# Type-routed expert MLP residual with gating, followed by a reaction-diffusion residual

A Trainium2 kernel in Tile, and a series of changes to it. Each change is traced through the code, then its result is given.

`order_batches` sorts the 128 batches by type into padded groups of four slots and leaves the group table in `tab` and the gather rows in `gidx`. The main loop walks the items: two shared MLPs for row block 0, 36 expert groups, then 30 shared items for row blocks 1 to 15. Each has eight steps, and `down` runs `LAG` = 2 steps behind `up`. TensorE multiplies float32r high and low parts made by ScalarE, VectorE and GpSimd, and `evacuate` sends expert results to the DRAM tile `eo_d` and shared results to `sh` or `yb`. `gate` computes the three softmax weights once, `load_out` gathers expert rows by `gidx`, and `diffuse` applies the stencil and stores the output. Work tiles rotate through tags such as `t4` (18 slots), `t2` (8) and `yb` (3), and Tile supplies every semaphore wait, most of them from tracked dependencies between tile accesses.

## The reference

~~~python
import numpy as np
import jax
import jax.numpy as jnp
def _softmax(x, axis=-1):
    return jax.nn.softmax(x, axis=axis)
def _gelu(x):
    return jax.nn.gelu(x, approximate=True)
def _silu(x):
    return jax.nn.silu(x)
def _sigmoid(x):
    return jax.nn.sigmoid(x)
def _layernorm(x, axis=-1, eps=1e-05):
    m = jnp.mean(x, axis=axis, keepdims=True)
    v = jnp.var(x, axis=axis, keepdims=True)
    return (x - m) / jnp.sqrt(v + eps)
def _scatter_add(tgt, idx, src, axis=0):
    return tgt.at[idx].add(src)
def _segment_sum(src, seg, n):
    return jax.ops.segment_sum(src, seg, n)
kernel_name = 'mk_cond_resid_d2_seqx_r4_6b2098'
def setup_inputs(seed: int=0):
    np.random.seed(seed)
    _w = jnp.asarray
    def _rec_inputs():
        import jax
        import jax.numpy as jnp
        _rk = jax.random.key(seed)
        x = -0.0003929 + 0.9999 * jax.random.normal(jax.random.fold_in(_rk, 1), (128, 64, 256), jnp.float32)
        _lenS = 64 - jax.random.randint(jax.random.fold_in(_rk, 7), (128,), 0, max(1, 64 // 4) + 1, jnp.int32)
        _lenS2 = 64 - jax.random.randint(jax.random.fold_in(_rk, 8), (128,), 0, max(1, 64 // 4) + 1, jnp.int32)
        itok_B_0_2 = jax.random.randint(jax.random.fold_in(_rk, 11), (128,), 0, 3, jnp.int32)
        condB_zX = jax.random.uniform(jax.random.fold_in(_rk, 12), (128,), jnp.float32, 0.0, 0.983423)
        condB_zY = jax.random.uniform(jax.random.fold_in(_rk, 13), (128,), jnp.float32, 0.0, 0.979075)
        condB_zR = jax.random.uniform(jax.random.fold_in(_rk, 14), (128,), jnp.float32, 0.0, 0.9968)
        return (x, itok_B_0_2, condB_zX, condB_zY, condB_zR)
    x, itok_B_0_2, condB_zX, condB_zY, condB_zR = _rec_inputs()
    def _L0_cond_setup():
        import jax, jax.numpy as jnp
        import numpy as np
        B, S, D, F, E = (8, 512, 256, 1024, 5)
        def _dense(x, wi_, wo_):
            return jax.nn.relu(x @ wi_) @ wo_
        key = jax.random.key(seed)
        ks = jax.random.split(key, 9)
        sc = 0.02
        return {'hidden_states': jax.random.normal(ks[0], (B, S, D), jnp.float32), 'type_label': jax.random.randint(ks[1], (B,), 0, E, jnp.int32), 'wi': jax.random.normal(ks[2], (E, D, F), jnp.float32) * sc, 'wo': jax.random.normal(ks[3], (E, F, D), jnp.float32) * sc, 'swi': jax.random.normal(ks[4], (2, D, F), jnp.float32) * sc, 'swo': jax.random.normal(ks[5], (2, F, D), jnp.float32) * sc, 'g1': jax.random.normal(ks[6], (3 * D, D), jnp.float32) * sc, 'g2': jax.random.normal(ks[7], (D, 3), jnp.float32) * sc}
    _L0_cond_all = _L0_cond_setup()
    _L0_cond_in = {k: v for k, v in _L0_cond_all.items() if k in ('wi', 'wo', 'swi', 'swo', 'g1', 'g2')}
    del _L0_cond_all
    def _L1_cond_setup():
        import jax, jax.numpy as jnp
        import numpy as np
        key = jax.random.key(seed)
        k1, k2, k3, k4 = jax.random.split(key, 4)
        B, H, W = (64, 256, 256)
        return {'y': jax.random.uniform(k1, (B, H, W), dtype=jnp.float32), 'zX': jax.random.uniform(k2, (B, 1), dtype=jnp.float32), 'zY': jax.random.uniform(k3, (B, 1), dtype=jnp.float32), 'zR': jax.random.uniform(k4, (B, 1), dtype=jnp.float32), 'dx': 1, 'dy': 1}
    _L1_cond_all = _L1_cond_setup()
    _L1_cond_in = {k: v for k, v in _L1_cond_all.items() if k in ()}
    del _L1_cond_all
    return {'x': x, 'itok_B_0_2': itok_B_0_2, 'condB_zX': condB_zX, 'condB_zY': condB_zY, 'condB_zR': condB_zR, 'L0_cond_wi': _L0_cond_in['wi'], 'L0_cond_wo': _L0_cond_in['wo'], 'L0_cond_swi': _L0_cond_in['swi'], 'L0_cond_swo': _L0_cond_in['swo'], 'L0_cond_g1': _L0_cond_in['g1'], 'L0_cond_g2': _L0_cond_in['g2']}
def reference(x, itok_B_0_2, condB_zX, condB_zY, condB_zR, L0_cond_wi, L0_cond_wo, L0_cond_swi, L0_cond_swo, L0_cond_g1, L0_cond_g2):
    import jax
    import jax.numpy as jnp
    def _L0_cond_ref(hidden_states, type_label, wi, wo, swi, swo, g1, g2):
        import jax, jax.numpy as jnp
        import numpy as np
        B, S, D, F, E = (8, 512, 256, 1024, 5)
        def _dense(x, wi_, wo_):
            return jax.nn.relu(x @ wi_) @ wo_
        x = hidden_states
        s0 = _dense(x, swi[0], swo[0])
        s1 = _dense(x, swi[1], swo[1])
        wi_sel = wi[type_label]
        wo_sel = wo[type_label]
        h = jax.nn.relu(jnp.einsum('bsd,bdf->bsf', x, wi_sel))
        eo = jnp.einsum('bsf,bfd->bsd', h, wo_sel)
        gate_in = jnp.concatenate([eo[:, 0], s0[:, 0], s1[:, 0]], axis=-1)
        w = jax.nn.softmax(jax.nn.relu(gate_in @ g1) @ g2, axis=-1)
        w = w[:, :, None, None]
        return eo * w[:, 0] + s0 * w[:, 1] + s1 * w[:, 2]
    def _L1_cond_ref(y, zX, zY, zR, dx, dy):
        import jax, jax.numpy as jnp
        import numpy as np
        yp_x = jnp.pad(y, ((0, 0), (0, 0), (1, 1)), mode='reflect')
        lap_x = (yp_x[:, :, :-2] - 2.0 * y + yp_x[:, :, 2:]) / (dx * dx)
        yp_y = jnp.pad(y, ((0, 0), (1, 1), (0, 0)), mode='reflect')
        lap_y = (yp_y[:, :-2, :] - 2.0 * y + yp_y[:, 2:, :]) / (dy * dy)
        du_dt = zX[:, :, None] * lap_x + zY[:, :, None] * lap_y + zR[:, :, None] * y * (1.0 - y)
        return du_dt
    x = x + _L0_cond_ref(x, itok_B_0_2, L0_cond_wi, L0_cond_wo, L0_cond_swi, L0_cond_swo, L0_cond_g1, L0_cond_g2)
    x = x + _L1_cond_ref(x, condB_zX[:, None], condB_zY[:, None], condB_zR[:, None], 1, 1)
    return x
_drawn_inputs = setup_inputs
def setup_inputs(seed=0):
    import zlib
    import numpy as np
    out = dict(_drawn_inputs(seed))
    spreads = {}
    factors = {'L0_cond_g1': 8.0, 'L0_cond_g2': 8.0}
    for name, (base, spread) in spreads.items():
        noise = np.random.default_rng([zlib.crc32(name.encode()), seed]).standard_normal(out[name].shape)
        drawn = base * np.exp(spread * noise) if base else spread * noise
        out[name] = jnp.asarray(drawn.astype(out[name].dtype))
    for name, factor in factors.items():
        out[name] = (out[name] * factor).astype(out[name].dtype)
    return out
~~~

## The kernel

This version passes the check below.

~~~python
from contextlib import ExitStack
import concourse.bass as bass
import concourse.tile as tile
from concourse import mybir
from concourse._compat import with_exitstack
from concourse.masks import make_identity
F32 = mybir.dt.float32
F32R = mybir.dt.float32r
I32 = mybir.dt.int32
AF = mybir.ActivationFunctionType
ALU = mybir.AluOpType
AX = mybir.AxisListType
SP = mybir.EngineType.SP
P = 128
B, S, D, F = 128, 64, 256, 1024
NE = 5
NF = F // P
NB = 4
NG = B // NB + NE - 1
NSLOT = NG * NB
ST = 4
NT = S // ST
LAG = 2
@with_exitstack
def cond_resid_kernel(ctx: ExitStack, tc: tile.TileContext, xg, xs, xn, itok, z, we, ws, g1, g2, out):
    nc = tc.nc
    const = ctx.enter_context(tc.tile_pool(name="const", bufs=1))
    wpool = ctx.enter_context(tc.tile_pool(name="wpool", bufs=1))
    pool4 = ctx.enter_context(tc.tile_pool(name="pool4", bufs=18))
    pool2 = ctx.enter_context(tc.tile_pool(name="pool2", bufs=8))
    hpool = ctx.enter_context(tc.tile_pool(name="hpool", bufs=4))
    opool = ctx.enter_context(tc.tile_pool(name="opool", bufs=2))
    pup = ctx.enter_context(tc.tile_pool(name="pup", bufs=3, space=bass.MemoryType.PSUM))
    pacc = ctx.enter_context(tc.tile_pool(name="pacc", bufs=4, space=bass.MemoryType.PSUM))
    pms = ctx.enter_context(tc.tile_pool(name="pms", bufs=1, space=bass.MemoryType.PSUM))
    dram = ctx.enter_context(tc.tile_pool(name="dram", bufs=1, space=bass.MemoryType.DRAM))
    eo_d = dram.tile([NSLOT * NT, ST * D], F32, name="eo_d")
    wsp = [[wpool.tile([P, 2, 512], F32R, name=f"ws{e}_{f}") for f in range(NF)] for e in range(2)]
    wsr = {}
    def load_ws(e, f, eng):
        r = pool2.tile([P, 512], F32, tag="t2", name=f"wsr{e}_{f}")
        eng.dma_start(r, ws[e, :, f, :])
        wsr[e, f] = r
    def split(dst_hi, dst_lo, src, lo_eng):
        nc.scalar.activation(dst_hi, src, AF.Copy)
        lo_eng.tensor_tensor(dst_lo, src, dst_hi.bitcast(F32), ALU.subtract)
    def split_ws(e, f):
        r = wsr.pop((e, f))
        split(wsp[e][f][:, 0, :], wsp[e][f][:, 1, :], r, nc.vector)
    xsraw, xsp = {}, {}
    def load_xs(t):
        r = pool4.tile([P, 2, ST * B], F32, tag="t4", name=f"xsr{t}")
        for k in range(2):
            nc.sync.dma_start(r[:, k, :], xs[t, :, k, :])
        xsraw[t] = r
        xsp[t] = (
            pool4.tile([P, 2, ST * B], F32R, tag="t4", name=f"xsh{t}"),
            pool4.tile([P, 2, ST * B], F32R, tag="t4", name=f"xsl{t}"),
        )
    def split_xs(t, k, lo_eng):
        hi, lo = xsp[t]
        split(hi[:, k, :], lo[:, k, :], xsraw[t][:, k, :], lo_eng)
    load_xs(0)
    for f in range(4):
        load_ws(0, f, nc.scalar)
    it_i = const.tile([P, 1], I32, name="it_i")
    nc.gpsimd.dma_start(it_i, itok)
    zt = const.tile([P, 3], F32, name="zt")
    nc.gpsimd.dma_start(zt, z)
    split_xs(0, 0, nc.vector)
    split_ws(0, 0)
    split_xs(0, 1, nc.vector)
    split_ws(0, 1)
    g1t = opool.tile([P, 6, D], F32, tag="yb", bufs=3, name="g1t")
    g2t = const.tile([P, 2, 3], F32, name="g2t")
    ident = const.tile([P, P], F32, name="ident")
    tab = const.tile([1, NG, 8], I32, name="tab")
    gidx = const.tile([P, NT], I32, name="gidx")
    def order_batches():
        make_identity(nc, ident)
        tri = const.tile([P, P], F32, name="tri")
        nc.gpsimd.memset(tri, 1.0)
        nc.gpsimd.affine_select(
            out=tri, in_=tri, compare_op=ALU.is_gt, fill=0.0, base=0, pattern=[[1, P]], channel_multiplier=-1
        )
        ones = const.tile([P, P], F32, name="ones")
        nc.gpsimd.memset(ones, 1.0)
        io_i = const.tile([P, NSLOT], I32, name="io_i")
        nc.gpsimd.iota(io_i, pattern=[[1, NSLOT]], base=0, channel_multiplier=0)
        io = const.tile([P, NSLOT], F32, name="io")
        nc.vector.tensor_copy(io, io_i)
        bc_i = const.tile([P, 1], I32, name="bc_i")
        nc.gpsimd.iota(bc_i, pattern=[[0, 1]], base=0, channel_multiplier=1)
        bc = const.tile([P, 1], F32, name="bc")
        nc.vector.tensor_copy(bc, bc_i)
        it = const.tile([P, 1], F32, name="it")
        nc.vector.tensor_copy(it, it_i)
        nc.vector.tensor_scalar(it, it, 0.0, float(NE - 1), ALU.max, ALU.min)
        oh = const.tile([P, NE], F32, name="oh")
        nc.vector.tensor_scalar(oh, io[:, :NE], it, None, ALU.is_equal)
        pm = pms.tile([P, 512], F32, tag="ms", name="pm_cnt")
        nc.tensor.matmul(pm[:, 0:NE], lhsT=tri, rhs=oh, start=True, stop=True)
        rank = const.tile([P, NE], F32, name="rank")
        nc.vector.tensor_copy(rank, pm[:, 0:NE])
        pm2 = pms.tile([P, 512], F32, tag="ms", name="pm_tot")
        nc.tensor.matmul(pm2[:, 0:NE], lhsT=ones, rhs=oh, start=True, stop=True)
        cnt = const.tile([P, NE], I32, name="cnt")
        nc.vector.tensor_scalar(cnt, pm2[:, 0:NE], float(NB - 1), None, ALU.add)
        nc.vector.tensor_scalar(cnt, cnt, -NB, None, ALU.bitwise_and)
        pad = const.tile([P, NE], F32, name="pad")
        nc.vector.tensor_copy(pad, cnt)
        base = const.tile([P, NE], F32, name="base")
        nc.vector.memset(base, 0.0)
        for e in range(1, NE):
            nc.vector.tensor_add(base[:, e : e + 1], base[:, e - 1 : e], pad[:, e - 1 : e])
        nc.vector.tensor_add(rank, rank, base)
        nc.vector.tensor_mul(rank, rank, oh)
        slot = const.tile([P, 1], F32, name="slot")
        nc.vector.tensor_reduce(slot, rank, AX.X, ALU.add)
        gf = const.tile([P, NT], F32, name="gf")
        slot16 = const.tile([P, 1], F32, name="slot16")
        nc.vector.tensor_scalar(slot16, slot, float(NT), None, ALU.mult)
        nc.vector.tensor_scalar(gf, io[:, :NT], slot16, None, ALU.add)
        nc.vector.tensor_copy(gidx, gf)
        own = const.tile([P, NSLOT], F32, name="own")
        nc.vector.tensor_scalar(own, io, slot, None, ALU.is_equal)
        pm3 = pms.tile([P, 512], F32, tag="ms", name="pm_perm")
        nc.tensor.matmul(pm3[0:1, 0:NSLOT], lhsT=bc, rhs=own, start=True, stop=True)
        nc.vector.memset(tab, 0)
        nc.vector.tensor_copy(tab[:, :, 0:NB], pm3[0:1, 0:NSLOT].rearrange("p (g j) -> p g j", j=NB))
        ge = const.tile([1, NG], F32, name="ge")
        gt = const.tile([1, NG], F32, name="gt")
        first = io[0:1, :].rearrange("p (g j) -> p g j", j=NB)[:, :, 0:1].rearrange("p g j -> p (g j)")
        nc.vector.tensor_scalar(ge, first, base[0:1, 1:2], None, ALU.is_ge)
        for e in range(2, NE):
            nc.vector.tensor_scalar(gt, first, base[0:1, e : e + 1], None, ALU.is_ge)
            nc.vector.tensor_add(ge, ge, gt)
        nc.vector.tensor_copy(tab[:, :, NB : NB + 1].rearrange("p g j -> p (g j)"), ge)
    graw, gw, gxr, gx = {}, {}, {}, {}
    def load_group(g):
        skip = "the table's entries are bounded on the chip"
        _, vals = nc.values_load_multi_w_load_instructions(
            tab[0:1, g, 0:NB], engines=(SP,), min_val=0, max_val=B - 1, skip_runtime_bounds_check_because=skip
        )
        ev = nc.values_load(
            tab[0:1, g, NB : NB + 1], engines=(SP,), min_val=0, max_val=NE - 1, skip_runtime_bounds_check_because=skip
        )
        xr = pool2.tile([P, NB, 2 * S], F32, tag="t2", name=f"gxr{g}")
        for j in range(NB):
            nc.sync.dma_start(xr[:, j, :], xg[bass.ds(vals[j], 1), :, :].rearrange("o p k -> p (o k)"))
        gxr[g] = xr
        for h in range(NF // 2):
            r = pool4.tile([P, 2, 512], F32, tag="t4", name=f"gwr{g}_{h}")
            nc.sync.dma_start(r, we[bass.ds(ev, 1), :, 2 * h : 2 * h + 2, :].rearrange("o p f c -> p (o f) c"))
            graw[g, h] = r
    def split_group_x(g):
        hi = pool2.tile([P, 2, NB, S], F32R, tag="t2", name=f"gxh{g}")
        lo = pool2.tile([P, 2, NB, S], F32R, tag="t2", name=f"gxl{g}")
        src = gxr.pop(g).rearrange("p j (k s) -> p k j s", k=2)
        nc.scalar.activation(hi, src, AF.Copy)
        nc.gpsimd.tensor_tensor(lo, src, hi.bitcast(F32), ALU.subtract)
        gx[g] = (hi.rearrange("p k j s -> p k (j s)"), lo.rearrange("p k j s -> p k (j s)"))
    def split_group_w(g, f):
        w = pool4.tile([P, 2, 512], F32R, tag="t4", name=f"gw{g}_{f}")
        split(w[:, 0, :], w[:, 1, :], graw[g, f // 2][:, f % 2, :], nc.vector)
        gw[g, f] = w
    xnat, eot, yb = {}, {}, {}
    sh = [const.tile([P, ST, D], F32, name=f"sh{e}") for e in range(2)]
    wgt = const.tile([P, 3], F32, name="wgt")
    cz = const.tile([P, 2], F32, name="cz")
    def load_out(t):
        xnat[t] = pool4.tile([P, ST, D], F32, tag="t4", name=f"xn{t}")
        nc.sync.dma_start(xnat[t], xn[:, t * ST : (t + 1) * ST, :])
        eot[t] = pool4.tile([P, ST * D], F32, tag="t4", name=f"eo{t}")
        nc.gpsimd.indirect_dma_start(
            out=eot[t],
            out_offset=None,
            in_=eo_d[:, :],
            in_offset=bass.IndirectOffsetOnAxis(ap=gidx[:, t : t + 1], axis=0),
        )
    def gate():
        giT = pool4.tile([P, 6, P], F32, tag="t4", name="giT")
        srcs = [eot[0][:, 0:D], sh[0][:, 0, :], sh[1][:, 0, :]]
        for i in range(6):
            pt = pms.tile([P, 512], F32, tag="ms", name=f"pt{i}")
            nc.tensor.transpose(pt[:, 0:P], srcs[i // 2][:, (i % 2) * P : (i % 2 + 1) * P], ident)
            nc.vector.tensor_copy(giT[:, i, :], pt[:, 0:P])
        gh = const.tile([P, 2, P], F32, name="gh")
        for m in range(2):
            ph = pms.tile([P, 512], F32, tag="ms", name=f"pgh{m}")
            for i in range(6):
                nc.tensor.matmul(
                    ph[:, 0:P], lhsT=g1t[:, i, m * P : (m + 1) * P], rhs=giT[:, i, :], start=(i == 0), stop=(i == 5)
                )
            nc.vector.tensor_scalar(gh[:, m, :], ph[:, 0:P], 0.0, None, ALU.max)
        pl = pms.tile([P, 512], F32, tag="ms", name="pl")
        for m in range(2):
            nc.tensor.matmul(pl[:, 0:3], lhsT=gh[:, m, :], rhs=g2t[:, m, :], start=(m == 0), stop=(m == 1))
        nmx = const.tile([P, 1], F32, name="nmx")
        lg = const.tile([P, 3], F32, name="lg")
        nc.vector.tensor_copy(lg, pl[:, 0:3])
        nc.vector.tensor_reduce(nmx, lg, AX.X, ALU.max)
        nc.vector.tensor_scalar(nmx, nmx, -1.0, None, ALU.mult)
        nc.scalar.activation(lg, lg, AF.Exp, bias=nmx)
        sm = const.tile([P, 1], F32, name="sm")
        nc.vector.tensor_reduce(sm, lg, AX.X, ALU.add)
        nc.vector.reciprocal(sm, sm)
        nc.vector.tensor_scalar(wgt, lg, sm, None, ALU.mult)
        nc.vector.tensor_add(cz[:, 0:1], zt[:, 0:1], zt[:, 1:2])
        nc.vector.tensor_scalar(cz[:, 0:1], cz[:, 0:1], -2.0, 1.0, ALU.mult, ALU.add)
        nc.vector.tensor_add(cz[:, 0:1], cz[:, 0:1], zt[:, 2:3])
        nc.vector.tensor_scalar(cz[:, 1:2], zt[:, 2:3], -1.0, None, ALU.mult)
    def start_y(t):
        y = opool.tile([P, ST + 2, D], F32, tag="yb", bufs=3, name=f"yb{t}")
        yb[t] = y
        nc.vector.scalar_tensor_tensor(
            y[:, 2:, :].rearrange("p s d -> p (s d)"),
            eot.pop(t),
            wgt[:, 0:1],
            xnat.pop(t).rearrange("p s d -> p (s d)"),
            ALU.mult,
            ALU.add,
        )
        if t > 0:
            nc.scalar.activation(y[:, 0:2, :], yb[t - 1][:, ST : ST + 2, :], AF.Copy)
    def diffuse(t, r0, n, mirror=False):
        y = yb[t]
        c = y[:, r0 : r0 + n, :]
        a = pool4.tile([P, ST, D], F32, tag="t4", name=f"la{t}_{r0}")
        nc.gpsimd.tensor_tensor(a[:, :n, 1 : D - 1], c[:, :, 0 : D - 2], c[:, :, 2:D], ALU.add)
        nc.gpsimd.tensor_scalar(a[:, :n, 0 : D : D - 1], c[:, :, 1 : D - 1 : D - 3], 2.0, None, ALU.mult)
        b = pool4.tile([P, ST, D], F32, tag="t4", name=f"lb{t}_{r0}")
        below = y[:, r0 - 1 : r0 - 1 + n, :] if mirror else y[:, r0 + 1 : r0 + 1 + n, :]
        nc.gpsimd.tensor_tensor(b[:, :n, :], y[:, r0 - 1 : r0 - 1 + n, :], below, ALU.add)
        q = pool4.tile([P, ST, D], F32, tag="t4", name=f"lq{t}_{r0}")
        nc.scalar.activation(q[:, :n, :], c, AF.Identity, bias=cz[:, 0:1], scale=cz[:, 1:2])
        nc.vector.tensor_mul(q[:, :n, :], q[:, :n, :], c)
        nc.vector.scalar_tensor_tensor(q[:, :n, :], a[:, :n, :], zt[:, 0:1], q[:, :n, :], ALU.mult, ALU.add)
        nc.vector.scalar_tensor_tensor(q[:, :n, :], b[:, :n, :], zt[:, 1:2], q[:, :n, :], ALU.mult, ALU.add)
        s0 = ST * t + r0 - 2
        nc.sync.dma_start(out[:, s0 : s0 + n, :], q[:, :n, :])
    def finish_y(t):
        if t == 0:
            nc.scalar.activation(yb[0][:, 1:2, :], yb[0][:, 3:4, :], AF.Copy)
            diffuse(0, 2, ST - 1)
        else:
            diffuse(t, 1, ST)
            yb.pop(t - 1, None)
        if t == NT - 1:
            diffuse(t, ST + 1, 1, mirror=True)
    items = [("S", 0, 0), ("S", 0, 1)] + [("E", g, 0) for g in range(NG)]
    items += [("S", t, e) for t in range(1, NT) for e in range(2)]
    hbuf, accs = {}, {}
    def up(n, f):
        kind, a, e = items[n]
        if kind == "S":
            w, (xh, xl), cols = wsp[e][f], xsp[a], ST * B
        else:
            w, (xh, xl), cols = gw[a, f], gx[a], NB * S
        ps = pup.tile([P, 512], F32, tag="up", name=f"up{n}_{f}")
        todo = [(k, wp, xx) for k in range(2) for wp, xx in ((0, xh), (0, xl), (1, xh))]
        for i, (k, wp, xx) in enumerate(todo):
            nc.tensor.matmul(
                ps[:, :cols],
                lhsT=w[:, wp, k * P : (k + 1) * P],
                rhs=xx[:, k, :],
                start=(i == 0),
                stop=(i == len(todo) - 1),
            )
        h = hpool.tile([P, 2, 512], F32R, tag="h", name=f"h{n}_{f}")
        nc.scalar.activation(h[:, 0, :cols], ps[:, :cols], AF.Relu)
        nc.vector.scalar_tensor_tensor(
            h[:, 1, :cols], ps[:, :cols], 0.0, h[:, 0, :cols].bitcast(F32), ALU.max, ALU.subtract
        )
        hbuf[n, f] = h
    def down(n, f):
        kind, a, e = items[n]
        w = wsp[e][f] if kind == "S" else gw.pop((a, f))
        m = ST if kind == "S" else NB * S // P
        h = hbuf.pop((n, f))
        if f == 0:
            accs[n] = [pacc.tile([P, 2, D], F32, tag="acc", name=f"acc{n}_{i}") for i in range(m)]
        for i in range(m):
            acc = accs[n][i]
            nc.tensor.matmul(
                acc, lhsT=h[:, 0, i * P : (i + 1) * P], rhs=w[:, :, 256:512], start=(f == 0), stop=False,
                skip_group_check=True,
            )
            nc.tensor.matmul(
                acc[:, 0, :], lhsT=h[:, 1, i * P : (i + 1) * P], rhs=w[:, 0, 256:512], start=False, stop=(f == NF - 1),
                skip_group_check=True,
            )
            if f == NF - 1:
                evacuate(n, i)
        if f == NF - 1:
            del accs[n]
    def evacuate(n, i):
        kind, a, e = items[n]
        acc = accs[n][i]
        if kind == "E":
            o = opool.tile([P, D], F32, tag="ge", bufs=3, name=f"ge{n}_{i}")
            nc.scalar.activation(o, acc[:, 0, :], AF.Copy)
            nc.vector.tensor_add(o, acc[:, 1, :], o)
            m = NB * S // P
            rows = eo_d.rearrange("r (s d) -> (r s) d", d=D)[(a * m + i) * P : (a * m + i + 1) * P, :]
            nc.sync.dma_start(rows, o)
        elif a == 0:
            o = sh[e][:, i, :]
            nc.scalar.activation(o, acc[:, 0, :], AF.Copy)
            nc.vector.tensor_add(o, acc[:, 1, :], o)
        else:
            o = yb[a][:, 2 + i, :]
            for half in range(2):
                nc.vector.scalar_tensor_tensor(o, acc[:, half, :], wgt[:, 1 + e : 2 + e], o, ALU.mult, ALU.add)
    def ahead(n, f):
        kind, a, e = items[n]
        nxt = items[n + 1] if n + 1 < len(items) else None
        if n == 0:
            if f == 0:
                order_batches()
            if f + 4 < NF:
                load_ws(0, f + 4, nc.sync)
            elif f == NF - 4:
                nc.sync.dma_start(g1t, g1)
                nc.sync.dma_start(g2t, g2)
            if f + 4 >= NF:
                load_ws(1, f + 4 - NF, nc.sync)
            if f + 2 < NF:
                split_ws(0, f + 2)
            else:
                split_ws(1, f + 2 - NF)
        if n == 1:
            if f == 0:
                for c in range(4, NF):
                    load_ws(1, c, nc.sync)
                load_group(0)
            if f + 2 < NF:
                split_ws(1, f + 2)
        if kind == "E":
            if f == 0:
                if a + 1 < NG:
                    load_group(a + 1)
                if a == NG - 2:
                    load_xs(1)
        if nxt and nxt[0] == "E":
            if f == 4:
                split_group_x(nxt[1])
            split_group_w(nxt[1], f)
        if nxt and nxt[0] == "S" and nxt[2] == 0 and f in (2, 4):
            split_xs(nxt[1], f // 2 - 1, nc.gpsimd)
        if kind == "S" and a > 0:
            if e == 0 and f == 0 and a + 1 < NT:
                load_xs(a + 1)
            if a == 1 and e == 0:
                if f == LAG:
                    load_out(0)
                    load_out(1)
                if f == LAG + 1:
                    gate()
                if f == LAG + 2:
                    start_y(0)
                    for i in range(2):
                        yy = yb[0][:, 2:, :]
                        nc.vector.scalar_tensor_tensor(yy, sh[i], wgt[:, 1 + i : 2 + i], yy, ALU.mult, ALU.add)
                    finish_y(0)
                    start_y(1)
            elif e == 0 and f == LAG + 2:
                start_y(a)
            if e == 0 and f == LAG + 3 and a + 1 < NT:
                load_out(a + 1)
    steps = [(n, f) for n in range(len(items)) for f in range(NF)]
    for i in range(len(steps) + LAG):
        if i < len(steps):
            ahead(*steps[i])
            up(*steps[i])
        if i >= LAG:
            n, f = steps[i - LAG]
            down(n, f)
            kind, a, e = items[n]
            if kind == "S" and a > 0 and e == 1 and f == NF - 1:
                finish_y(a)
def kernel(x, itok_B_0_2, condB_zX, condB_zY, condB_zR, L0_cond_wi, L0_cond_wo, L0_cond_swi, L0_cond_swo, L0_cond_g1, L0_cond_g2):
    import concourse.bacc as bacc
    import numpy as np
    from concourse.bass_utils import run_bass_kernel_spmd
    x = np.asarray(x)
    def weights(wi, wo):
        wi, wo = np.asarray(wi), np.asarray(wo)
        e = wi.shape[0]
        a = wi.reshape(e, 2, P, NF, P).transpose(0, 2, 3, 1, 4).reshape(e, P, NF, 2 * P)
        b = wo.reshape(e, NF, P, D).transpose(0, 2, 1, 3)
        return np.ascontiguousarray(np.concatenate([a, b], axis=-1))
    arrays = {
        "xg": np.ascontiguousarray(x.reshape(B, S, 2, P).transpose(0, 3, 2, 1)).reshape(B, P, 2 * S),
        "xs": np.ascontiguousarray(x.reshape(B, NT, ST, 2, P).transpose(1, 4, 3, 2, 0)).reshape(NT, P, 2, ST * B),
        "xn": np.ascontiguousarray(x),
        "itok": np.ascontiguousarray(np.asarray(itok_B_0_2).reshape(B, 1)),
        "z": np.ascontiguousarray(np.stack([np.asarray(v) for v in (condB_zX, condB_zY, condB_zR)], axis=1)),
        "we": weights(L0_cond_wi, L0_cond_wo),
        "ws": weights(L0_cond_swi, L0_cond_swo),
        "g1": np.ascontiguousarray(np.asarray(L0_cond_g1).reshape(6, P, D).transpose(1, 0, 2)),
        "g2": np.ascontiguousarray(np.asarray(L0_cond_g2).reshape(2, P, 3).transpose(1, 0, 2)),
    }
    nc = bacc.Bacc("TRN2", target_bir_lowering=False, num_devices=1)
    args = [
        nc.dram_tensor(f"{n}_in", a.shape, mybir.dt.from_np(a.dtype), kind="ExternalInput").ap()
        for n, a in arrays.items()
    ]
    args.append(nc.dram_tensor("y_out", (B, S, D), F32, kind="ExternalOutput").ap())
    with tile.TileContext(nc) as tc:
        cond_resid_kernel(tc, *args)
    r = run_bass_kernel_spmd(nc, [{f"{n}_in": a for n, a in arrays.items()}], core_ids=[0])
    return r.results[0]["y_out"]
~~~

## The check

Each version is built for the chip and then run in the instruction-level simulator with its race detector on. The run must end, and the outputs must be finite and agree with the reference within bounds. A version can fail by a data race (a PSUM bank conflict among them), a semaphore race, a deadlock, NaN or inf, wrong values, a read of memory that it has not written, or a refusal by the build. The simulator fills memory that was never written with NaN and refuses most reads of bytes that still belong to an earlier tile. Tile gives a tile its slot at its first write; tiles of one tag take their slots in the order in which the code first writes them, while other ready work may be reordered; a deadlock over slots is found when the kernel is built.

## Change 1, to the kernel above

~~~diff
--- before.py
+++ after.py
@@ -18,6 +18,7 @@
 NB = 4
 NG = B // NB + NE - 1
 NSLOT = NG * NB
+NSURE = B // NB + 1
 ST = 4
 NT = S // ST
 LAG = 2
@@ -136,6 +137,14 @@
             nc.vector.tensor_scalar(gt, first, base[0:1, e : e + 1], None, ALU.is_ge)
             nc.vector.tensor_add(ge, ge, gt)
         nc.vector.tensor_copy(tab[:, :, NB : NB + 1].rearrange("p g j -> p (g j)"), ge)
+        nc.vector.tensor_add(tab[:, 0, NB + 1 : NB + 2], base[0:1, NE - 1 : NE], pad[0:1, NE - 1 : NE])
+    def clear_spare():
+        zero = pool4.tile([P, ST * D], F32, tag="t4", name="zero")
+        nc.vector.memset(zero, 0.0)
+        r0, r1 = NSURE * NB * NT, NSLOT * NT
+        for r in range(r0, r1, P):
+            n = min(P, r1 - r)
+            nc.sync.dma_start(eo_d[r : r + n, :], zero[:n, :])
     graw, gw, gxr, gx = {}, {}, {}, {}
     def load_group(g):
         skip = "the table's entries are bounded on the chip"
@@ -250,6 +259,7 @@
             diffuse(t, ST + 1, 1, mirror=True)
     items = [("S", 0, 0), ("S", 0, 1)] + [("E", g, 0) for g in range(NG)]
     items += [("S", t, e) for t in range(1, NT) for e in range(2)]
+    n_sure, n_all = 2 + NSURE, 2 + NG
     hbuf, accs = {}, {}
     def up(n, f):
         kind, a, e = items[n]
@@ -314,7 +324,9 @@
                 nc.vector.scalar_tensor_tensor(o, acc[:, half, :], wgt[:, 1 + e : 2 + e], o, ALU.mult, ALU.add)
     def ahead(n, f):
         kind, a, e = items[n]
-        nxt = items[n + 1] if n + 1 < len(items) else None
+        nxt = None if n + 1 == len(items) else items[n_all] if n + 1 == n_sure else items[n + 1]
+        if n_sure <= n < n_all:
+            nxt = None
         if n == 0:
             if f == 0:
                 order_batches()
@@ -338,9 +350,9 @@
                 split_ws(1, f + 2)
         if kind == "E":
             if f == 0:
-                if a + 1 < NG:
+                if a + 1 < NSURE:
                     load_group(a + 1)
-                if a == NG - 2:
+                if a == NSURE - 2:
                     load_xs(1)
         if nxt and nxt[0] == "E":
             if f == 4:
@@ -368,17 +380,31 @@
                 start_y(a)
             if e == 0 and f == LAG + 3 and a + 1 < NT:
                 load_out(a + 1)
-    steps = [(n, f) for n in range(len(items)) for f in range(NF)]
-    for i in range(len(steps) + LAG):
-        if i < len(steps):
-            ahead(*steps[i])
-            up(*steps[i])
-        if i >= LAG:
-            n, f = steps[i - LAG]
-            down(n, f)
-            kind, a, e = items[n]
-            if kind == "S" and a > 0 and e == 1 and f == NF - 1:
-                finish_y(a)
+    def stream(n0, n1):
+        steps = [(n, f) for n in range(n0, n1) for f in range(NF)]
+        for i in range(len(steps) + LAG):
+            if i < len(steps):
+                ahead(*steps[i])
+                up(*steps[i])
+            if i >= LAG:
+                n, f = steps[i - LAG]
+                down(n, f)
+                kind, a, e = items[n]
+                if kind == "S" and a > 0 and e == 1 and f == NF - 1:
+                    finish_y(a)
+    stream(0, n_sure)
+    total = nc.values_load(
+        tab[0:1, 0, NB + 1 : NB + 2], min_val=0, max_val=NSLOT,
+        skip_runtime_bounds_check_because="the table's entries are bounded on the chip",
+    )
+    for g in range(NSURE, NG):
+        with tc.If(total > g * NB):
+            load_group(g)
+            split_group_x(g)
+            for f in range(NF):
+                split_group_w(g, f)
+            stream(2 + g, 3 + g)
+    stream(n_all, len(items))
 def kernel(x, itok_B_0_2, condB_zX, condB_zY, condB_zR, L0_cond_wi, L0_cond_wo, L0_cond_swi, L0_cond_swo, L0_cond_g1, L0_cond_g2):
     import concourse.bacc as bacc
     import numpy as np
~~~

The change always runs the first NSURE expert groups, puts each later group under its own tc.If on a padded slot total stored in tab, splits the step loop into separately drained streams, and defines clear_spare. Two things are to be checked: whether every eo_d row that gidx makes load_out gather is written when groups are skipped, and whether t4 has slots for the gw tiles split up front beside xsp[1].

A batch's `slot` is its expert's `base` plus a rank below that expert's count, so every owned slot lies below `base` plus `pad` of the last expert, the sum stored in `tab[:, 0, NB + 1 : NB + 2]`. Group g covers slots 4g to 4g+3, which are `eo_d` rows 64g to 64g+63, and `gidx` names row 16·slot + t. Groups 0 to 32 always run. An owned slot in group 33, 34 or 35 makes `total > g * NB` true, so its block runs. `load_out` stands in `stream(n_all, len(items))`, after every block, and its tracked read of `eo_d` waits for those writes.

`stream(0, n_sure)` drains, so group 32's `gw` tiles are popped and `xsraw[1]` is split and released. Only the two tiles of `xsp[1]` remain, leaving 16 of 18 `t4` slots. A `tc.If` body is scheduled as one unit. This one writes four `gwr` and eight `gw` tiles, 12 in all, and three of eight `t2` tiles. `ahead` adds none, because `nxt` is None and `a + 1 < NSURE` is false.

Verdict: it passes the check.

Result: the version passed the check.

## Change 2, on top of change 1

~~~diff
--- before.py
+++ after.py
@@ -346,6 +346,7 @@
                 for c in range(4, NF):
                     load_ws(1, c, nc.sync)
                 load_group(0)
+                clear_spare()
             if f + 2 < NF:
                 split_ws(1, f + 2)
         if kind == "E":
@@ -367,9 +368,9 @@
                 if f == LAG:
                     load_out(0)
                     load_out(1)
-                if f == LAG + 1:
+                if f == NF - 3:
                     gate()
-                if f == LAG + 2:
+                if f == NF - 2:
                     start_y(0)
                     for i in range(2):
                         yy = yb[0][:, 2:, :]
~~~

The change calls clear_spare after load_group(0), so that the spare rows of eo_d are zeroed, and moves gate, start_y(0), finish_y(0) and start_y(1) to later steps of the first S item after the experts. Two things are to be checked: whether the zero writes cover only spare rows and land before any group's results there, and whether yb[1] and wgt are written before evacuate uses them.

`clear_spare` starts at r0 = 33·4·16 = 2112 and ends at r1 = 144·16 = 2304, with one DMA of 128 rows and one of 64. A group owns 64 rows of `eo_d`, so groups 0 to 32 end at row 2111 and the zeros touch only groups 33 to 35. Their `nc.sync.dma_start(rows, o)` comes later in the code, inside the `tc.If` blocks, on the same tile. The write-after-write dependence is tracked, so it waits for the zero DMA's completion. With `zero`, the two `xsp[0]` tiles and group 0's four `gwr` and eight `gw` tiles, `t4` needs 15 of 18 slots.

In the last stream, iteration i runs `ahead` for step i and then `down` for step i − 2. For item 38, `gate` writes `wgt` at iteration 5, and `start_y(1)` creates `yb[1]` at iteration 6. `evacuate(38, i)` is called from `down(38, 7)`, at iteration 9, so both are written earlier in the code and the tracked reads wait for them. `g1t`, `yb0` and `yb1` fill the three `yb` buffers, and `t4` holds at most 13 tiles here.

Verdict: it passes the check.

Result: the version passed the check.

## Change 3, to the kernel above

~~~diff
--- before.py
+++ after.py
@@ -226,13 +226,13 @@
     def diffuse(t, r0, n, mirror=False):
         y = yb[t]
         c = y[:, r0 : r0 + n, :]
-        a = pool4.tile([P, ST, D], F32, tag="t4", name=f"la{t}_{r0}")
+        a = opool.tile([P, ST, D], F32, tag="la", name=f"la{t}_{r0}")
         nc.gpsimd.tensor_tensor(a[:, :n, 1 : D - 1], c[:, :, 0 : D - 2], c[:, :, 2:D], ALU.add)
         nc.gpsimd.tensor_scalar(a[:, :n, 0 : D : D - 1], c[:, :, 1 : D - 1 : D - 3], 2.0, None, ALU.mult)
-        b = pool4.tile([P, ST, D], F32, tag="t4", name=f"lb{t}_{r0}")
+        b = opool.tile([P, ST, D], F32, tag="lb", name=f"lb{t}_{r0}")
         below = y[:, r0 - 1 : r0 - 1 + n, :] if mirror else y[:, r0 + 1 : r0 + 1 + n, :]
         nc.gpsimd.tensor_tensor(b[:, :n, :], y[:, r0 - 1 : r0 - 1 + n, :], below, ALU.add)
-        q = pool4.tile([P, ST, D], F32, tag="t4", name=f"lq{t}_{r0}")
+        q = opool.tile([P, ST, D], F32, tag="lq", name=f"lq{t}_{r0}")
         nc.scalar.activation(q[:, :n, :], c, AF.Identity, bias=cz[:, 0:1], scale=cz[:, 1:2])
         nc.vector.tensor_mul(q[:, :n, :], q[:, :n, :], c)
         nc.vector.scalar_tensor_tensor(q[:, :n, :], a[:, :n, :], zt[:, 0:1], q[:, :n, :], ALU.mult, ALU.add)
~~~

The change gives the three work tiles of diffuse, formerly t4 tiles of pool4, their own tags la, lb and lq in opool with two buffers each, leaving pool4 at 18 buffers. Two things are to be checked: whether all pools, with the six added buffers, fit in an SBUF partition, and whether two buffers per tag suffice for successive diffuse calls, including the two in the last finish_y.

The new tiles are `[P, ST, D]` in F32, 4 × 256 × 4 = 4 KiB per partition. `opool` has `bufs=2` by default, so `la`, `lb` and `lq` cost 8 KiB each, 24 KiB together. `yb` already takes 3 × 6 KiB and `ge` 3 × 1 KiB, so `opool` asks for 45 KiB. `pool4` gives nothing back, because it keeps 18 buffers of 4 KiB, 72 KiB.

The pools opened before `opool` are `const` at 14.3 KiB, `wpool` at 64, `pool4` at 72, `pool2` at 16 and `hpool` at 16, which makes 182.3 KiB. The Trainium skill, page "SBUF — State Buffer", puts the usable partition at 224 − 16 = 208 KiB. Only about 25.7 KiB remain, and 45 do not fit.

On rotation, every reader of `a`, `b` and `q` lies in the same `diffuse` call, the last being the output DMA. The final `finish_y` makes two calls, which use two tiles per tag, and a third call would wait only for the first to finish. Two buffers are enough, but the build stops when `opool` is placed.

Verdict: the build refuses it.

Result: the version was refused by the build.

~~~text
ValueError: Not enough space for pool "opool" with 45 kb per partition, max_allocated=0 in MemoryType.SB. There was 25.53125 kb per partition left
  Pool allocated at kernel.py:32
  line 411, in kernel: cond_resid_kernel(tc, *args)
~~~

## Change 4, on top of change 2

~~~diff
--- before.py
+++ after.py
@@ -398,8 +398,8 @@
         tab[0:1, 0, NB + 1 : NB + 2], min_val=0, max_val=NSLOT,
         skip_runtime_bounds_check_because="the table's entries are bounded on the chip",
     )
-    for g in range(NSURE, NG):
-        with tc.If(total > g * NB):
+    with tc.If(total > NSURE * NB):
+        for g in range(NSURE, NG):
             load_group(g)
             split_group_x(g)
             for f in range(NF):
~~~

The change replaces one tc.If per spare group with a single tc.If on total > NSURE * NB, inside which all groups from NSURE to NG are loaded, split and streamed in turn. Two things are to be checked: whether groups lying beyond total have valid tab entries and write only eo_d rows no batch owns, and whether t4 and t2 slots turn over between groups within one block.

For a slot no batch owns, the column of `own` is all zero, so the matmul into `pm3` yields 0 and `tab` names batch 0. `ge` counts at most four bases, so the expert entry is 0 to 4. A group beyond `total` therefore loads valid data and writes only its own 64 rows of `eo_d`, which no entry of `gidx` names.

One body now holds three groups. Each writes four `gwr` and eight `gw` tiles, so 36 `t4` tiles pass over 18 slots, and nine `t2` tiles over eight. A `tc.If` body is scheduled as one unit that cannot interleave with outside work, so it starts only once the slots its tiles use are free: all 18 of `t4`. Nothing outside holds `t2`.

Item 34 wrote the high and low tiles of `xsp[1]`, so 16 slots are free. Those two are released only after `up` of items 38 and 39 has read them. `up38_0` belongs to tag `up` and is first written after the block's `up35_0`. The block waits for `xsp[1]`, `xsp[1]` waits for `up38_0`, and `up38_0` waits for the block.

Verdict: it deadlocks.

Result: the version deadlocked.

~~~text
DeadlockException: Deadlock detected!
Tile gwr33_0_6379 (needed by I-6361, BassTileConditionalBlock from kernel.py::401) is waiting for a slot of tag 't4' of pool 'pool4' (bufs=18); only 2 of that tag's slots are held (by xsh1_6060, xsl1_6061), but this control-flow block can't start until as many are free as its body uses.
If the tiles on a line above must be live at the same time, raise bufs= for their tag or give some of them another tag.
  line 437, in kernel: with tile.TileContext(nc) as tc:
~~~

## Change 5, on top of change 1

~~~diff
--- before.py
+++ after.py
@@ -138,13 +138,6 @@
             nc.vector.tensor_add(ge, ge, gt)
         nc.vector.tensor_copy(tab[:, :, NB : NB + 1].rearrange("p g j -> p (g j)"), ge)
         nc.vector.tensor_add(tab[:, 0, NB + 1 : NB + 2], base[0:1, NE - 1 : NE], pad[0:1, NE - 1 : NE])
-    def clear_spare():
-        zero = pool4.tile([P, ST * D], F32, tag="t4", name="zero")
-        nc.vector.memset(zero, 0.0)
-        r0, r1 = NSURE * NB * NT, NSLOT * NT
-        for r in range(r0, r1, P):
-            n = min(P, r1 - r)
-            nc.sync.dma_start(eo_d[r : r + n, :], zero[:n, :])
     graw, gw, gxr, gx = {}, {}, {}, {}
     def load_group(g):
         skip = "the table's entries are bounded on the chip"
@@ -325,7 +318,7 @@
     def ahead(n, f):
         kind, a, e = items[n]
         nxt = None if n + 1 == len(items) else items[n_all] if n + 1 == n_sure else items[n + 1]
-        if n_sure <= n < n_all:
+        if n == n_all - 1:
             nxt = None
         if n == 0:
             if f == 0:
@@ -350,7 +343,7 @@
                 split_ws(1, f + 2)
         if kind == "E":
             if f == 0:
-                if a + 1 < NSURE:
+                if a + 1 not in (NSURE, NG):
                     load_group(a + 1)
                 if a == NSURE - 2:
                     load_xs(1)
@@ -397,13 +390,12 @@
         tab[0:1, 0, NB + 1 : NB + 2], min_val=0, max_val=NSLOT,
         skip_runtime_bounds_check_because="the table's entries are bounded on the chip",
     )
-    for g in range(NSURE, NG):
-        with tc.If(total > g * NB):
-            load_group(g)
-            split_group_x(g)
-            for f in range(NF):
-                split_group_w(g, f)
-            stream(2 + g, 3 + g)
+    with tc.If(total > NSURE * NB):
+        load_group(NSURE)
+        split_group_x(NSURE)
+        for f in range(NF):
+            split_group_w(NSURE, f)
+        stream(n_sure, n_all)
     stream(n_all, len(items))
 def kernel(x, itok_B_0_2, condB_zX, condB_zY, condB_zR, L0_cond_wi, L0_cond_wo, L0_cond_swi, L0_cond_swo, L0_cond_g1, L0_cond_g2):
     import concourse.bacc as bacc
~~~

The change deletes the uncalled clear_spare and puts all spare groups under a single tc.If, loading only the first up front while ahead prefetches and splits the others during one pipelined stream. Two things are to be checked: whether each spare group is loaded and split exactly once before its up, and whether t4 has slots for the current gw tiles, the next group's tiles and xsp[1].

Before the stream, `load_group(NSURE)` and the splits prepare group 33. In `ahead`, `a + 1 not in (NSURE, NG)` loads group 34 from item 35 and group 35 from item 36, and skips 33 and 36. `nxt` is the following group for items 35 and 36 and None for item 37. Each spare group is thus loaded and split once, with `split_group_x` (at f == 4 for groups 34 and 35) and all eight `split_group_w` calls done before its first `up`.

The body's `t4` tiles number 3 × (4 `gwr` + 8 `gw`) = 36, on a tag of 18. At most 15 are live at one step, but a `tc.If` body is one scheduling unit: it starts only when every slot its tiles use is free, and 36 tiles use all 18.

Item 34 has split `xsraw[1]`, and the two `xsp[1]` tiles keep two slots, leaving 16. Their readers are `up` of items 38 and 39 in `stream(n_all, len(items))`. The PSUM tile `up38_0` must follow the block's `up35_0` in tag `up`. The block needs those two slots, their release needs `up38_0`, and `up38_0` needs the block, so nothing advances.

Verdict: it deadlocks.

Result: the version deadlocked.

~~~text
DeadlockException: Deadlock detected!
Tile gwr33_0_6375 (needed by I-6357, BassTileConditionalBlock from kernel.py::393) is waiting for a slot of tag 't4' of pool 'pool4' (bufs=18); only 2 of that tag's slots are held (by xsh1_6056, xsl1_6057), but this control-flow block can't start until as many are free as its body uses.
If the tiles on a line above must be live at the same time, raise bufs= for their tag or give some of them another tag.
  line 428, in kernel: with tile.TileContext(nc) as tc:
~~~
